# A change to a kernel

A Trainium2 kernel in Tile for eight cores. Each change is traced through the code before it is run; then its result is given, and at the end why.

## The inputs

From the reference program:

~~~python
kernel_name = 'mk_conv_preact_d2_conv_nchw32_a29c12'
~~~

The reference program's inputs, by name, type and shape, before any split over the cores:

~~~text
x: bfloat16 [16, 32, 256, 256]
L0_conv_w_c1: bfloat16 [8, 32]
L0_conv_w_c2: bfloat16 [128, 8]
L0_conv_weight1: bfloat16 [4, 32, 32, 3, 3]
L0_conv_weight2: bfloat16 [4, 32, 32, 3, 3]
L0_conv_weight3: bfloat16 [4, 32, 32, 3, 3]
L1_conv_weight: bfloat16 [32, 32, 64, 64]
L1_conv_bias: bfloat16 [32, 1, 1]
~~~

## The kernel

This version passes the check below.

~~~python
import numpy as np
from concourse import mybir, bass
from concourse.bass import RemoteDMATransfer, Dst
from concourse.libnrt import PhysicalAddress, get_dma_mask_from_physical, logical_to_physical_core_id
from concourse.kernels.custom_comms.mesh import tile_mesh_alltoall_device
BF = mybir.dt.bfloat16
F32 = mybir.dt.float32
ALU = mybir.AluOpType
ACTF = mybir.ActivationFunctionType
AX = mybir.AxisListType
GROUPS = [list(range(8))]
WP = 260
NI = 2
def input_shard_spec():
    return {"x": (("core_a", "core_b", "hbm"), None, None, None)}
def _tables():
    t = {}
    cm = np.arange(128) % 32
    p2 = np.arange(128) % 32
    t["a1"] = np.concatenate(
        [(p2[:, None] // 2 == cm[None, :] // 2) / 8.0, (p2[:, None] == np.arange(32)[None, :]) / 4.0], 1)
    t["rw"] = np.arange(128)[:, None] == 32 + np.arange(64)[None, :]
    t["id128"] = np.eye(128)
    t["i4"] = (p2[:, None] == np.arange(32)[None, :]) * 1.0
    t["m4"] = (np.arange(128)[:, None] // 32 == np.arange(4)[None, :]) * 1.0
    k = np.arange(64)
    kh = (k // 8) * 8 + (k % 2) * 4 + (k % 8) // 2 + 96
    kw = np.arange(64) + 96
    h = np.arange(256)
    ah = 2 * np.pi * ((h[:, None] * kh[None, :]) % 256) / 256
    bw = 2 * np.pi * ((h[:, None] * kw[None, :]) % 256) / 256
    f1 = np.concatenate([np.cos(ah), np.sin(ah)], 1)
    t["f1"] = f1.reshape(128, 2, 128).reshape(128, 256)
    f2c = np.concatenate([np.cos(bw), np.sin(bw)], 1)
    f2s = np.concatenate([-np.sin(bw), np.cos(bw)], 1)
    f2 = np.stack([f2c, f2s], 1).reshape(2, 128, 2, 128)
    t["f2"] = f2.transpose(1, 0, 2, 3).reshape(128, 512)
    cb = np.stack([np.cos(bw) + np.sin(bw), np.cos(bw) - np.sin(bw)], 0)
    t["cb"] = cb.transpose(2, 0, 1).reshape(64, 512)
    g = np.stack([np.cos(ah), np.sin(ah)], 0).reshape(2, 128, 2, 64)
    t["gm"] = g.transpose(0, 3, 2, 1).reshape(128, 256)
    return {n: np.ascontiguousarray(a, dtype=np.float32) for n, a in t.items()}
def kernel(tc, ins, outs):
    nc = tc.nc
    x, out = ins["x"], outs[0]
    w5 = ins["L1_conv_weight"]
    V, S, G, T = nc.vector, nc.scalar, nc.gpsimd, nc.tensor
    pid = nc.sync.partition_id()
    with tc.tile_pool(name="dram", bufs=1, space=bass.MemoryType.DRAM) as dp, \
         tc.tile_pool(name="sb", bufs=1) as sp, \
         tc.tile_pool(name="psc", bufs=3, space=bass.MemoryType.PSUM) as psc, \
         tc.tile_pool(name="psl", bufs=2, space=bass.MemoryType.PSUM) as psl:
        def conv_ps():
            return psc.tile([128, 4, 256], F32, name="cps", tag="cps")
        turn = [0]
        def l1_ps(i=0):
            turn[0] += 1
            if i and turn[0] % 2:
                return conv_ps()[:, 0:2, :].rearrange("p a b -> p (a b)")
            return psl.tile([128, 512], F32, name="lps", tag="lps")[:]
        raws = {}
        def load_rows(i, j, n):
            h = j // 32
            if j % 32 == 0:
                raws[i, h] = sp.tile([128, 32, WP], BF, name="raw", tag=f"big{i}{h}")
            v = x[i].rearrange("c (m g) w -> g c m w", g=4)
            for g in range(4):
                nc.sync.dma_start(out=raws[i, h][32 * g:32 * g + 32, j % 32:j % 32 + n, 2:258], in_=v[g, :, j:j + n, :])
        for j, n in ((0, 16), (16, 16), (32, 16), (48, 8), (56, 8)):
            load_rows(0, j, n)
        dum = sp.tile([128, 2], F32, name="dum")
        V.memset(dum[:], 1.0)
        S.activation(dum[:, 1:2], dum[:, 0:1], ACTF.Sqrt)
        tab = {n: nc.inline_tensor(a, name="tab_" + n) for n, a in _tables().items()}
        def const(n, dt, shape):
            t = sp.tile(shape, dt, name="c_" + n)
            G.dma_start(t[:], tab[n][:])
            return t
        wnat = []
        for ci, nm in enumerate(("L0_conv_weight1", "L0_conv_weight2", "L0_conv_weight3")):
            t = sp.tile([128, 288], BF, name=f"wnat{ci}")
            nc.sync.dma_start(out=t[:], in_=ins[nm].rearrange("e o c a b -> (e o) (c a b)"))
            wnat.append(t)
        biasb = sp.tile([128, 1], BF, name="biasb")
        for g in range(4):
            nc.sync.dma_start(out=biasb[32 * g:32 * g + 32, :], in_=ins["L1_conv_bias"].rearrange("o a b -> o (a b)"))
        a1 = const("a1", F32, [128, 160])
        wc1b = sp.tile([32, 8], BF, name="wc1b")
        G.dma_start(out=wc1b[:], in_=ins["L0_conv_w_c1"].rearrange("k c -> c k"))
        wc2b = sp.tile([8, 4, 32], BF, name="wc2b")
        wc2v = ins["L0_conv_w_c2"].rearrange("(o e) k -> k e o", e=4)
        for e in range(4):
            G.dma_start(out=wc2b[:, e, :], in_=wc2v[:, e, :])
        m4 = const("m4", F32, [128, 4])
        i4 = const("i4", BF, [128, 32])
        Z = sp.tile([128, 260], BF, name="Z")
        V.memset(Z[:], 0.0)
        Z4 = Z[:, 0:256].unsqueeze(1).to_broadcast([128, 4, 256])
        RX = 20
        def ring(n, r):
            t = sp.tile([128, r, WP], BF, name=n)
            if n != "xB":
                G.memset(t[:, :, 0:2], 0.0)
                G.memset(t[:, :, 258:260], 0.0)
            return t
        xB, g1, d1, g2, d2 = ring("xB", RX), ring("g1", 12), ring("d1", 12), ring("g2", 8), ring("d2", 12)
        Wc = [sp.tile([128, 3, 3, 2, 32], BF, name=f"Wc{i}") for i in range(NI)]
        for i in range(NI):
            G.memset(Wc[i][:], 0.0)
        rw = const("rw", BF, [128, 64])
        f1 = const("f1", BF, [128, 256])
        f2 = const("f2", BF, [128, 512])
        id128 = const("id128", BF, [128, 128])
        cb = const("cb", BF, [64, 512])
        gm = const("gm", BF, [128, 256])
        ND = (20, 24)
        bnst = [sp.tile([128, ND[i], 6], F32, name=f"bnst{i}") for i in range(NI)]
        acc = [sp.tile([128, 2, 8], F32, name=f"acc{i}") for i in range(NI)]
        for i in range(NI):
            V.memset(acc[i][:], 0.0)
        def bn(i, col, t, o):
            V.bn_stats(bnst[i][:, col, :], t[:, o:o + 2, 2:258])
        def sums(i, col, t, o, n):
            j1 = sp.tile([128, n, 256], BF, name="junk", tag="recv1")
            S.activation(j1[:], t[:, o:o + n, 2:258], ACTF.Copy, accum_out=acc[i][:, 0, col:col + 1])
            S.activation(j1[:], t[:, o:o + n, 2:258], ACTF.Square, accum_out=acc[i][:, 1, col:col + 1])
        gns, cbias = [], []
        def rsqrt(a):
            V.tensor_scalar(a, a, 1e-5, None, ALU.add)
            S.activation(a, a, ACTF.Sqrt)
            S.activation(dum[:, 1:2], dum[:, 0:1], ACTF.Exp)
            V.reciprocal(a, a)
        def warm(n):
            for _ in range(n):
                pj = conv_ps()
                T.matmul(pj[:, 0:2, :], id128[:], raws[0, 0][:, 0:2, 2:258], start=True, stop=True)
        def weights(i, alone=False):
            mv = sp.tile([128, 2], F32, name=f"mv{i}")
            V.bn_aggr(mv[:], bnst[i][:])
            s2 = sp.tile([128, 2], F32, name=f"s2_{i}")
            sa = sp.tile([128, 2], F32, name=f"sa_{i}")
            V.reduce_sum(sa[:], acc[i][:], axis=AX.X)
            V.tensor_tensor(s2[:, 1:2], mv[:, 0:1], mv[:, 0:1], ALU.mult)
            V.tensor_tensor(s2[:, 1:2], s2[:, 1:2], mv[:, 1:2], ALU.add)
            V.tensor_copy(s2[:, 0:1], mv[:, 0:1])
            V.tensor_scalar(s2[:], s2[:], ND[i] / 32.0, None, ALU.mult)
            V.scalar_tensor_tensor(s2[:], sa[:], 1.0 / 16384.0, s2[:], ALU.mult, ALU.add)
            yield
            ps = l1_ps()
            T.matmul(ps[:, 0:2], a1[:, 0:128], s2[:], start=True, stop=True)
            T.matmul(ps[0:32, 2:3], a1[:, 128:160], s2[:, 0:1], start=True, stop=True)
            yield
            gs = sp.tile([128, 2], F32, name=f"gs{i}")
            V.tensor_copy(gs[:], ps[:, 0:2])
            gn = sp.tile([128, 2], F32, name=f"gn{i}")
            gap = sp.tile([32, 1], F32, name=f"gap{i}")
            V.tensor_copy(gn[:, 0:1], gs[:, 0:1])
            V.tensor_tensor(gn[:, 1:2], gs[:, 0:1], gs[:, 0:1], ALU.mult)
            V.tensor_tensor(gn[:, 1:2], gs[:, 1:2], gn[:, 1:2], ALU.subtract)
            rsqrt(gn[:, 1:2])
            V.tensor_scalar(gap[:], ps[0:32, 2:3], gn[0:32, 0:1], gn[0:32, 1:2], ALU.subtract, ALU.mult)
            gns.append(gn)
            yield
            ps2 = l1_ps()
            T.matmul(ps2[0:8, 0:1], wc1[:], gap[:], start=True, stop=True)
            yield
            hT = sp.tile([8, 1], F32, name=f"hT{i}")
            V.tensor_scalar(hT[:], ps2[0:8, 0:1], 0.0, None, ALU.max)
            yield
            ps3 = l1_ps()
            for g in range(4):
                for e in range(4):
                    T.matmul(ps3[32 * g:32 * g + 32, e:e + 1], wc2[:, e], hT[:], start=True, stop=True)
            yield
            if alone:
                warm(5)
            mx = sp.tile([128, 1], F32, name=f"mx{i}")
            V.reduce_max(mx[:], ps3[:, 0:4], axis=AX.X)
            lg = sp.tile([128, 4], F32, name=f"lg{i}")
            V.tensor_scalar(lg[:], ps3[:, 0:4], mx[:], None, ALU.subtract)
            ex = sp.tile([128, 4], F32, name=f"ex{i}")
            sm = sp.tile([128, 1], F32, name=f"sm{i}")
            S.activation(ex[:], lg[:], ACTF.Exp, scale=1.0 / 30.0)
            if alone:
                edge_xb(i, 0)
                zv = Z[:, 0:2 * RX].rearrange("p (j w) -> p j w", w=2)
                V.tensor_scalar(xB[:, :, 0:2], zv, gn[:, 0:1], None, ALU.add)
                V.tensor_scalar(xB[:, :, 258:260], zv, gn[:, 0:1], None, ALU.add)
            for h in range(2):
                zv = Z[:, 0:64].rearrange("p (j w) -> p j w", w=2)
                V.tensor_scalar(raws[i, h][:, :, 0:2], zv, gn[:, 0:1], None, ALU.add)
                V.tensor_scalar(raws[i, h][:, :, 258:260], zv, gn[:, 0:1], None, ALU.add)
            V.reduce_sum(sm[:], ex[:], axis=AX.X)
            V.reciprocal(sm[:], sm[:])
            V.tensor_tensor(ex[:], ex[:], m4[:], ALU.mult)
            cf = sp.tile([128, 1], F32, name=f"cf{i}")
            V.reduce_sum(cf[:], ex[:], axis=AX.X)
            V.tensor_tensor(cf[:], cf[:], sm[:], ALU.mult)
            D = sp.tile([128, 32], BF, name=f"D{i}")
            V.tensor_scalar(D[:], i4[:], cf[:], None, ALU.mult)
            mb = sp.tile([128, 2], BF, name=f"mb{i}")
            V.tensor_copy(mb[:, 0:1], gn[:, 0:1])
            V.tensor_tensor(mb[:, 1:2], gn[:, 0:1], mb[:, 0:1], ALU.subtract)
            yield
            yield
            pw = conv_ps()
            for ci in range(3):
                wv = wnat[ci][:].rearrange("p (c k) -> p c k", k=9)
                for r in range(2):
                    for ky in range(3):
                        g = ky + r
                        for kx in range(3):
                            o = (kx * 2 + r) * 32
                            T.matmul(pw[32 * g:32 * g + 32, ci, o:o + 32], wv[:, :, ky * 3 + kx], D[:],
                                     start=True, stop=True)
            if alone:
                warm(3)
            pv = pw[:, 0:3, 0:192].rearrange("p i (k r o) -> p i k r o", k=3, r=2)
            for pr, r in ((slice(0, 96), 0), (slice(32, 64), 1), (slice(64, 128), 1)):
                V.tensor_scalar(Wc[i][pr, 0, :, r, :], pv[pr, 0, :, r, :], gn[pr, 1:2], None, ALU.mult)
            for ci in (1, 2):
                for pr, r in ((slice(0, 96), 0), (slice(32, 64), 1), (slice(64, 128), 1)):
                    S.copy(Wc[i][pr, ci, :, r, :], pv[pr, ci, :, r, :])
            yield
            yield
            pb = l1_ps()
            for half in range(2):
                for dx in range(3):
                    T.matmul(pb[64 * half:64 * half + 64, 0:2], Wc[i][:, 0, dx].rearrange("p r o -> p (r o)"), mb[:],
                             start=(dx == 0), stop=(dx == 2))
            yield
            cbi = sp.tile([128, 1], F32, name=f"cbi{i}")
            V.reduce_sum(cbi[:], pb[:, 0:2], axis=AX.X)
            V.tensor_scalar(cbi[:], cbi[:], -1.0, None, ALU.mult)
            cbias.append(cbi)
        def first_stats():
            col = 0
            for k, (j, nd, na) in enumerate(((0, 5, 6), (16, 5, 6), (32, 5, 6), (48, 3, 2), (56, 2, 4))):
                t, o = raws[0, j // 32], j % 32
                for n in range(nd):
                    bn(0, col, t, o + 2 * n)
                    col += 1
                sums(0, k, t, o + 2 * nd, na)
        bias = sp.tile([128, 1], F32, name="bias")
        nbias = sp.tile([128, 1], F32, name="nbias")
        wc1 = sp.tile([32, 8], F32, name="wc1")
        wc2 = sp.tile([8, 4, 32], F32, name="wc2")
        W2 = sp.tile([128, 4, 64, 64], BF, name="W2")
        G.memset(W2[:], 0.0)
        def build_w2(hf):
            wn = sp.tile([128, 2, 32, 64], BF, name="wn", tag="av")
            for s2 in range(2):
                for s in (2 * hf, 2 * hf + 1):
                    nc.sync.dma_start(out=wn[32 * s2:32 * s2 + 32, s % 2],
                                      in_=w5[:, :, bass.ds(pid * 8 + (4 * s2 + s), 1), :].rearrange("c o x y -> c o (x y)"))
                    if s2 or s:
                        row = 64 - pid * 8 - (4 * s2 + s)
                    else:
                        row = ((8 - pid) % 8) * 8
                    nc.sync.dma_start(out=wn[64 + 32 * s2:96 + 32 * s2, s % 2],
                                      in_=w5[:, :, bass.ds(row, 1), :].rearrange("c o x y -> c o (x y)"))
            for s2 in range(2):
                for s in (2 * hf, 2 * hf + 1):
                    G.tensor_copy(W2[32 * s2:32 * s2 + 32, s, :, 32 * s2:32 * s2 + 32],
                                  wn[32 * s2:32 * s2 + 32, s % 2].rearrange("c o y -> c y o"))
                    pr = slice(64 + 32 * s2, 96 + 32 * s2)
                    sv = wn[pr, s % 2].rearrange("c o y -> c y o")
                    G.tensor_copy(W2[pr, s, 0:1, 32 * s2:32 * s2 + 32], sv[:, 0:1, :])
                    G.tensor_copy(W2[pr, s, 1:64, 32 * s2:32 * s2 + 32], sv[:, 63:0:-1, :])
        def segs(j0, j1, *mods):
            j = j0
            while j < j1:
                n = min([j1 - j] + [m - (j + off) % m for off, m in mods])
                yield j, n
                j += n
        def load_xb(u):
            vb = x[0][:, 2:254, :].rearrange("c (m g) w -> g c m w", g=4)
            o = 4 * u % RX
            lo, hi = max(4 * u, 1), min(4 * u + 4, 64)
            if hi > lo:
                for g in range(4):
                    nc.sync.dma_start(out=xB[32 * g:32 * g + 32, o + lo - 4 * u:o + hi - 4 * u, 2:258],
                                      in_=vb[g, :, lo - 1:hi - 1, :])
            for g in range(2):
                if u == 0:
                    nc.sync.dma_start(out=xB[64 + 32 * g:96 + 32 * g, 0, 2:258], in_=x[0, :, g, :])
                if u == 16:
                    nc.sync.dma_start(out=xB[32 * g:32 * g + 32, o, 2:258], in_=x[0, :, 254 + g, :])
        def edge_xb(i, u):
            mean = gns[i][:, 0:1]
            if u == 0:
                V.tensor_scalar(xB[0:64, 0, :], Z[0:64, :], mean[0:64], None, ALU.add)
            if u == 16:
                V.tensor_scalar(xB[64:128, 64 % RX, :], Z[64:128, :], mean[64:128], None, ALU.add)
        def make_xb(i, u):
            lo, hi = max(4 * u, 1), min(4 * u + 4, 65)
            for j, n in segs(lo, hi, (-1, 32), (0, RX)):
                S.copy(xB[0:64, j % RX:j % RX + n, :], raws[i, (j - 1) // 32][64:128, (j - 1) % 32:(j - 1) % 32 + n, :])
            lo, hi = 4 * u, min(4 * u + 4, 64)
            if hi > lo:
                o = lo % RX
                V.tensor_copy(xB[64:128, o:o + hi - lo, :], raws[i, lo // 32][0:64, lo % 32:lo % 32 + hi - lo, :])
            edge_xb(i, u)
        places = []
        def piece():
            places[0]()
        def mms(i, ci, u, A, B, bmax, res=None):
            ps = conv_ps()
            for b in range(2):
                j0 = 4 * u + 2 * b
                if j0 > 64:
                    break
                if b:
                    piece()
                hi = min(j0 + 2, 65)
                ha, hb = A(max(j0, 1), hi), B(j0, min(hi, bmax + 1))
                for k in range(max(len(ha), len(hb))):
                    for dx in range(3):
                        w = Wc[i][:, ci, dx].rearrange("p r o -> p (r o)")
                        for half, hs in ((0, ha), (1, hb)):
                            if k < len(hs):
                                j, n, t, o = hs[k]
                                T.matmul(ps[64 * half:64 * half + 64, j - 4 * u:j - 4 * u + n, :], w,
                                         t[:, o:o + n, 1 + dx:257 + dx], start=(dx == 0), stop=(dx == 2 and not res))
                    if res:
                        for half, hs in ((0, ha), (1, hb)):
                            if k < len(hs):
                                j, n, t, o = hs[k]
                                t, o = res[half](j)
                                T.matmul(ps[64 * half:64 * half + 64, j - 4 * u:j - 4 * u + n, :], rw[:],
                                         t[:, o:o + n, 2:258], start=False, stop=True)
            return ps
        def src_ring(t, r, *mods):
            return lambda a, b: [(j, n, t, j % r) for j, n in segs(a, b, (0, r), *mods)]
        def src_raw(i):
            return lambda a, b: [(j, n, raws[i, (j - 1) // 32], (j - 1) % 32) for j, n in segs(a, b, (-1, 32))]
        def conv1(i, u):
            ps = mms(i, 0, u, src_raw(i), src_ring(xB, RX), 64)
            cbi = cbias[i]
            def ev(pr, j, n):
                S.activation(g1[pr, j % 12:j % 12 + n, 2:258], ps[pr, j - 4 * u:j - 4 * u + n, :], ACTF.Identity,
                             bias=cbi[pr, :])
            if u == 0:
                ev(slice(0, 128), 1, 3)
                ev(slice(96, 128), 0, 1)
                V.memset(g1[64:96, 0, 2:258], 0.0)
            elif u < 16:
                ev(slice(0, 128), 4 * u, 4)
            else:
                ev(slice(0, 96), 64, 1)
                V.memset(g1[96:128, 64 % 12, 2:258], 0.0)
            if u < 16:
                o = 4 * u % 12
                V.tensor_copy(d1[0:64, o:o + 4, :], g1[64:128, o:o + 4, :])
            for j, n in segs(max(4 * u, 1), min(4 * u + 4, 65), (0, 12), (-1, 12)):
                V.tensor_copy(d1[64:128, (j - 1) % 12:(j - 1) % 12 + n, :], g1[0:64, j % 12:j % 12 + n, :])
        def conv2(i, u):
            ps = mms(i, 1, u, src_ring(g1, 12), src_ring(d1, 12), 63)
            if u == 0:
                S.copy(g2[:, 1:4, 2:258], ps[:, 1:4, :])
                S.copy(g2[64:128, 0, 2:258], ps[64:128, 0, :])
                V.memset(g2[0:64, 0, 2:258], 0.0)
            elif u < 16:
                o = 4 * u % 8
                S.copy(g2[:, o:o + 4, 2:258], ps[:])
            else:
                S.copy(g2[0:64, 0, 2:258], ps[0:64, 0, :])
                V.memset(g2[64:128, 0, 2:258], 0.0)
            for j, n in segs(max(4 * u, 1), min(4 * u + 4, 65), (0, 8), (0, 12)):
                V.tensor_copy(d2[64:128, j % 12:j % 12 + n, :], g2[0:64, j % 8:j % 8 + n, :])
            if u < 16:
                for j, n in segs(4 * u, 4 * u + 4, (0, 8), (1, 12)):
                    V.tensor_copy(d2[0:64, (j + 1) % 12:(j + 1) % 12 + n, :], g2[64:128, j % 8:j % 8 + n, :])
        x1d = [dp.tile([32, 65, 4, 256], BF, name=f"x1d{i}", addr_space="Local") for i in range(NI)]
        st2 = [sp.tile([128, 2, 18], F32, name=f"st2_{i}") for i in range(NI)]
        for i in range(NI):
            G.memset(st2[i][:], 0.0)
        late = []
        def squares():
            while late:
                i, pr, s, t, col = late.pop(0)
                jk = sp.tile([128, 4, 256], BF, name="jk", tag="jk")
                S.activation(jk[pr, s, :], t, ACTF.Square, bias=nbias[pr, :], accum_out=st2[i][pr, 1, col:col + 1])
        def conv3(i, u, xr):
            ps = mms(i, 2, u, src_ring(d2, 12, (-1, 32)), src_ring(g2, 8, (0, RX)), 64,
                     (lambda j: (raws[i, (j - 1) // 32], (j - 1) % 32), lambda j: (xB, j % RX)))
            if not i and u + 5 < 17:
                load_xb(u + 5)
            dv = x1d[i][:].rearrange("c j g w -> g c j w")
            o = 4 * (u % 2)
            def add(pr, s, col):
                t = xr[pr, s.start + o:s.stop + o, :]
                V.scalar_tensor_tensor(t, ps[pr, s, :], bias[pr, :], Z4[pr, s, :], ALU.add, ALU.add,
                                       accum_out=st2[i][pr, 0, col:col + 1])
                late.append((i, pr, s, t, col))
            if u == 0:
                add(slice(0, 128), slice(1, 4), 0)
                add(slice(96, 128), slice(0, 1), 17)
            elif u < 16:
                add(slice(0, 128), slice(0, 4), u)
            else:
                add(slice(0, 96), slice(0, 1), 16)
            if u == 1:
                for g in range(4):
                    nc.sync.dma_start(out=dv[g, :, 1:8, :], in_=xr[32 * g:32 * g + 32, 1:8, :])
                nc.sync.dma_start(out=dv[3, :, 0, :], in_=xr[96:128, 0, :])
            elif u == 16:
                for g in range(3):
                    nc.sync.dma_start(out=dv[g, :, 64, :], in_=xr[32 * g:32 * g + 32, 0, :])
            elif u % 2 == 1:
                v = u // 2
                for g in range(4):
                    nc.sync.dma_start(out=dv[g, :, 8 * v:8 * v + 8, :], in_=xr[32 * g:32 * g + 32, :, :])
        x1T = {}
        def load_x1t(i, hc, e):
            if e == 0:
                x1T[i, hc] = sp.tile([128, 16, 2, 256], BF, name="x1T", tag=f"big{i}{hc}")
            src = x1d[i][:].rearrange("c j g w -> c (j g) w")[:, 3:259, :].rearrange("c (p t) w -> p c t w", t=2)
            nc.sync.dma_start(out=x1T[i, hc][16 * e:16 * e + 16], in_=src[16 * e:16 * e + 16, 16 * hc:16 * hc + 16])
        xrs = {}
        def conv_all(hook, end):
            for t in range(17 + 19):
                for i in range(NI):
                    s = t - 17 * i
                    if not 0 <= s < 19:
                        continue
                    if s < 17:
                        conv1(i, s)
                    piece()
                    if 2 <= s < 18:
                        conv2(i, s - 2)
                    piece()
                    squares()
                    if s >= 3 and (s - 3) % 2 == 0 and s < 19:
                        xrs[i] = sp.tile([128, 8, 256], BF, name="xr", tag="xr", bufs=2)
                    if s == 18:
                        xrs[i, 8] = sp.tile([128, 8, 256], BF, name="xr", tag="xr", bufs=2)
                    if 3 <= s:
                        conv3(i, s - 3, xrs[i])
                    if i and s + 2 < 17:
                        make_xb(i, s + 2)
                    if not i and 0 < s < 3:
                        load_xb(s + 2)
                    if not i and s == 14:
                        edge_xb(0, 16)
                    if s == 17:
                        conv2(i, 16)
                    if s == 18:
                        conv3(i, 16, xrs[i, 8])
                    piece()
                    done = (s - 4) // 2 if s < 18 else 8
                    was = (s - 5) // 2
                    for hc, first in ((0, 12), (1, 18)):
                        if s >= first:
                            for e in range(0 if s == first else was, done):
                                load_x1t(i, hc, e)
                    if i == 0 and s == 16:
                        make_xb(1, 0)
                        make_xb(1, 1)
                end(t)
                hook(t)
        r2s = {}
        def gn2(i):
            s2 = sp.tile([128, 2], F32, name=f"s22_{i}")
            V.reduce_sum(s2[:], st2[i][:], axis=AX.X)
            V.tensor_scalar(s2[:], s2[:], 1.0 / 16384.0, None, ALU.mult)
            V.tensor_tensor(s2[:, 0:1], s2[:, 0:1], bias[:], ALU.subtract)
            yield
            ps = l1_ps()
            T.matmul(ps[:, 0:2], a1[:, 0:128], s2[:], start=True, stop=True)
            yield
            gs = sp.tile([128, 2], F32, name=f"gs2{i}")
            V.tensor_copy(gs[:], ps[:, 0:2])
            r2 = sp.tile([128, 1], F32, name=f"r2{i}")
            V.tensor_tensor(r2[:], gs[:, 0:1], gs[:, 0:1], ALU.mult)
            V.tensor_tensor(r2[:], gs[:, 1:2], r2[:], ALU.subtract)
            rsqrt(r2[:])
            V.tensor_scalar(r2[:], r2[:], 1.0 / 65536.0, None, ALU.mult)
            r2s[i] = r2
        AT, spec, recv1, mixed, recv2, Tp, Vt = ({} for _ in range(7))
        def st1(i, c0):
            if c0 == 0:
                AT[i] = sp.tile([128, 2, 128, 32], BF, name="AT", tag="av")
            xt = x1T[i, c0 // 16]
            ps = l1_ps(i)
            pv = ps.rearrange("p (a c k) -> p a c k", a=2, c=2)
            for wt in range(2):
                for c in range(2):
                    for t in range(2):
                        T.matmul(pv[:, wt, c, :], xt[:, c0 % 16 + c, t, wt * 128:wt * 128 + 128],
                                 f1[:, t * 128:t * 128 + 128], start=(t == 0), stop=(t == 1))
            o = AT[i][:, :, :, c0:c0 + 2]
            iv = pv.rearrange("p a c k -> p a k c")
            if c0 % 4 == 0:
                S.copy(o, iv)
            else:
                V.tensor_copy(o, iv)
        f2v = f2[:].rearrange("p (a b f) -> p a b f", a=2, b=2)
        def st2p(i, q0):
            if q0 == 0:
                spec[i] = sp.tile([128, 8, 256], BF, name="spec", tag="spec")
            ps = l1_ps(i)
            for q in range(8):
                for e in range(2):
                    n = 0
                    for wt in range(2):
                        for cs in range(2):
                            k0 = cs * 64 + 2 * (q0 + q)
                            T.matmul(ps[64 * e:64 * e + 64, q * 64:q * 64 + 64],
                                     AT[i][:, wt, k0:k0 + 2, :].rearrange("p s c -> p (s c)"),
                                     f2v[:, wt, cs, 64 * e:64 * e + 64], start=(n == 0), stop=(n == 3))
                            n += 1
            o = spec[i][:, q0 // 4:q0 // 4 + 2, :].rearrange("p a f -> p (a f)")
            S.activation(o, ps, ACTF.Copy, scale=r2s[i][:])
        def a2a1(i):
            recv1[i] = sp.tile([128, 8, 256], BF, name="recv1", tag="recv1")
            tile_mesh_alltoall_device(tc, recv1[i][:], spec[i][:], replica_groups=GROUPS)
        def mix(i, spl):
            if spl == 0:
                mixed[i] = sp.tile([128, 8, 128], BF, name="mixed", tag="mixed")
            ps = l1_ps(i)
            pv = ps.rearrange("p (k b) -> p k b", k=64)
            for sph in range(2):
                s = spl * 2 + sph
                for kw in range(64):
                    T.matmul(pv[64 * sph:64 * sph + 64, kw, :], W2[:, s, kw, :],
                             recv1[i][:, :, s * 64 + kw], start=True, stop=True)
            V.tensor_copy(mixed[i][:, :, spl * 64:spl * 64 + 64].rearrange("p r f -> p f r"), pv)
        def a2a2(i):
            recv2[i] = sp.tile([128, 8, 128], BF, name="recv2", tag="recv2")
            tile_mesh_alltoall_device(tc, recv2[i][:], mixed[i][:], replica_groups=GROUPS)
        def tpose(i, r0):
            if r0 == 0:
                Tp[i] = sp.tile([64, 64, 32], BF, name="Tp", tag="spec")
            ps = l1_ps(i)
            for r in range(2):
                for spl in range(2):
                    n = (r * 2 + spl) * 128
                    T.matmul(ps[0:64, n:n + 128], recv2[i][:, r0 + r, spl * 64:spl * 64 + 64], id128[:],
                             start=True, stop=True)
            S.copy(Tp[i][:, r0 * 8:r0 * 8 + 16, :].rearrange("p k o -> p (k o)"), ps[0:64, :])
        def inv_a(i, o0):
            if o0 == 0:
                Vt[i] = sp.tile([128, 32, 256], BF, name="Vt", tag="av")
            ps = l1_ps(i)
            for o in range(2):
                for v in range(2):
                    T.matmul(ps[64 * v:64 * v + 64, o * 256:o * 256 + 256], Tp[i][:, :, o0 + o],
                             cb[:, v * 256:v * 256 + 256], start=True, stop=True)
            S.copy(Vt[i][:, o0:o0 + 2, :].rearrange("p o w -> p (o w)"), ps)
        def inv_b(i, o0, t):
            xt = x1T[i, o0 // 16]
            ps = l1_ps(i)
            T.matmul(ps, gm[:, t * 128:t * 128 + 128],
                     Vt[i][:, o0:o0 + 2, :].rearrange("p o w -> p (o w)"), start=True, stop=True)
            xv = xt[:, o0 % 16:o0 % 16 + 2, t, :]
            V.tensor_tensor(xv, ps.rearrange("p (o w) -> p o w", o=2), xv, ALU.add)
        def inverse(i):
            ops = []
            for n in range(18):
                if n < 16:
                    ops.append(lambda n=n: inv_a(i, 2 * n))
                if n >= 2:
                    for t in range(2):
                        ops.append(lambda n=n, t=t: inv_b(i, 2 * n - 4, t))
            return ops
        NS = 4
        rbuf = sp.tile([128, NS, 7, 512], BF, name="rbuf")
        oall = out.rearrange("(r i) c (p t) w -> i c p r (t w)", i=NI, t=2)
        oown = out.rearrange("(r i) c (p t) w -> r i p c (t w)", i=NI, t=2)
        def gather(i, c_lo, c_hi):
            def xch(c):
                return x1T[i, c // 16][:, c % 16].rearrange("p t w -> p (t w)")
            with tc.collective(replica_groups=GROUPS, shared_outs=[rbuf[:]], sems=2 * NS, alternate_barrier_sems=True) as cc:
                for arm in tc.SwitchCoreId([mybir.EngineType.Pool], n=128):
                    r = arm.logical % 8
                    phys = [logical_to_physical_core_id(arm.logical - r + s, arm.node_id_4) for s in range(8)]
                    pas = [PhysicalAddress.from_phys(p, node_id=arm.node_id_4) for p in phys]
                    if r == 0:
                        masks = [get_dma_mask_from_physical(arm.pa.phys, p) for p in phys]
                        tot = sum(bin(get_dma_mask_from_physical(p, arm.pa.phys)).count("1") for p in phys[1:])
                        free = 0xffff
                        eng = {}
                        for s in sorted(range(1, 8), key=lambda s: bin(masks[s]).count("1")):
                            e = masks[s] & free
                            eng[s] = e & -e
                            free &= ~eng[s]
                        cc.wait_entry_barrier(synchronizes=[rbuf[:]])
                        def credit(c):
                            k = c % NS
                            sem = cc.sems[NS + k]
                            cc.remote_sem_update(sem, pid=pas[1].pnc, routing_id=pas[1].rid, dma_engine_mask=eng[1],
                                                 release=[rbuf[:, k]])
                            cc.remote_dma_fused([RemoteDMATransfer(
                                dma_engine_mask=eng[s],
                                dst=Dst(rid=pas[s].rid, pnc=pas[s].pnc, write_sem=sem.sem)) for s in range(2, 8)])
                        for c in range(c_lo, c_hi):
                            k = c % NS
                            if c % 4 == 0:
                                nc.gpsimd.dma_start(out=oown[0, i][:, c:c + 4, :],
                                                    in_=x1T[i, c // 16][:, c % 16:c % 16 + 4].rearrange("p c t w -> p c (t w)"))
                            cc.wait_inc(cc.sems[k], tot, acquire=[rbuf[:, k]])
                            nc.gpsimd.dma_start(out=oall[i, c][:, 1:8, :], in_=rbuf[:, k])
                            if c - 1 >= c_lo and c - 1 + NS < c_hi:
                                credit(c - 1)
                    else:
                        mask = get_dma_mask_from_physical(arm.pa.phys, phys[0])
                        for c in range(c_lo, c_hi):
                            k = c % NS
                            if c - NS >= c_lo:
                                cc.wait_inc(cc.sems[NS + k], 1, block_collective=True)
                            cc.remote_dma(rbuf[:, k, r - 1, :], xch(c), remote_sem=cc.sems[k],
                                          pid=pas[0].pnc, routing_id=pas[0].rid, dma_engine_mask=mask)
        def schedule():
            for u in range(3):
                load_xb(u)
            first_stats()
            V.tensor_copy(wc1[:], wc1b[:])
            V.tensor_copy(wc2[:], wc2b[:])
            V.tensor_copy(bias[:], biasb[:])
            V.tensor_scalar(nbias[:], bias[:], -1.0, None, ALU.mult)
            for _ in weights(0, True):
                pass
            slots = {}
            def put(k, f):
                slots.setdefault(k, []).append(f)
            w1 = weights(1)
            for n in range(14):
                put(66 + 2 * n, lambda: next(w1, None))
            g2n = gn2(0)
            at = 112
            for n in range(3):
                put(at + 2 * n, lambda: next(g2n, None))
            at = 118
            for n in range(16):
                put(at + n // 2, lambda n=n: st1(0, 2 * n))
            at += 8
            for n in range(4):
                put(at + n, lambda n=n: st2p(0, 8 * n))
            at += 4
            put(at, lambda: a2a1(0))
            at += 10
            for n in range(2):
                put(at + n, lambda n=n: mix(0, n))
            at += 2
            put(at, lambda: a2a2(0))
            at += 9
            for n in range(4):
                put(at + n, lambda n=n: tpose(0, 2 * n))
            at += 4
            ops = inverse(0)
            for k, f in enumerate(ops):
                put(at + k // 2, f)
            put(at + len(ops) // 2, lambda: gather(0, 0, 20))
            now = [0]
            def place():
                for f in slots.pop(now[0], ()):
                    f()
                now[0] += 1
            def end(t):
                now[0] = 6 * t + 6
                for k in sorted(k for k in slots if k < now[0]):
                    for f in slots.pop(k):
                        f()
            def hook(t):
                if t in (0, 1, 3, 5):
                    load_rows(1, (t + 1) // 2 * 16, 16)
                if t in (2, 7):
                    build_w2(t // 7)
                if 3 <= t <= 10:
                    k = t - 3
                    rt, o = raws[1, k // 4], (k % 4) * 8
                    for n in range(3):
                        bn(1, 3 * k + n, rt, o + 2 * n)
                    sums(1, k, rt, o + 6, 2)
            places.append(place)
            conv_all(hook, end)
            squares()
            g2n = gn2(1)
            next(g2n, None)
            for n in range(16):
                st1(1, 2 * n)
                if n in (2, 6):
                    next(g2n, None)
            for n in range(4):
                st2p(1, 8 * n)
            a2a1(1)
            gather(0, 20, 25)
            mix(1, 0)
            mix(1, 1)
            a2a2(1)
            gather(0, 25, 32)
            for n in range(4):
                tpose(1, 2 * n)
            for f in inverse(1):
                f()
            gather(1, 0, 32)
        ET = mybir.EngineType
        with tc.manual_schedule(engines={ET.PE, ET.DVE, ET.Activation, ET.SP}):
            schedule()
~~~

## The check

Each version is built for the chip and then run in the instruction-level simulator with its race detector on. The run must end, and the outputs must be finite and agree with the reference within bounds. A version can fail by a data race, a semaphore race, a deadlock, NaN or inf, wrong values, a read of memory that it has not written, or a refusal by the build. The simulator fills memory that was never written with NaN and refuses most reads of bytes that still belong to an earlier tile. Tile gives a tile its slot at its first write; tiles of one tag take their slots in the order in which the code first writes them, while other ready work may be reordered; a deadlock over slots is found when the kernel is built. The race detector takes semaphore waits and drains, with what follows from them, as order. Queue order serves between TensorE's matmuls and transposes, except in the row-tile case below; on another engine it does not order a compute instruction's write after an earlier compute instruction's read, whatever the distance. It also counts as data races, when nothing orders them, two engines on one PSUM bank and 32-partition quadrant, reads included; two matmuls from different row tiles of one tiling mode into one bank and quadrant; and two Pool instructions in which different Q7 cores both read or both write the same 16 partitions, the cores being counted from each operand's start partition. A wait on an engine's compute instruction covers its earlier compute instructions. Most reads of SBUF or PSUM bytes last written under another tensor's name are refused, padding included.

## Change 1, to the kernel above

~~~diff
--- before.py
+++ after.py
@@ -600,7 +600,8 @@
                                 nc.gpsimd.dma_start(out=oown[0, i][:, c:c + 4, :],
                                                     in_=x1T[i, c // 16][:, c % 16:c % 16 + 4].rearrange("p c t w -> p c (t w)"))
                             cc.wait_inc(cc.sems[k], tot, acquire=[rbuf[:, k]])
-                            nc.gpsimd.dma_start(out=oall[i, c][:, 1:8, :], in_=rbuf[:, k])
+                            nc.gpsimd.dma_start(out=oall[i, c][:, 1:5, :], in_=rbuf[:, k, 0:4])
+                            nc.gpsimd.dma_start(out=oall[i, c][:, 5:8, :], in_=rbuf[:, k, 4:7])
                             if c - 1 >= c_lo and c - 1 + NS < c_hi:
                                 credit(c - 1)
                     else:
@@ -626,7 +627,7 @@
                 slots.setdefault(k, []).append(f)
             w1 = weights(1)
             for n in range(14):
-                put(66 + 2 * n, lambda: next(w1, None))
+                put(65 + 5 * n // 2, lambda: next(w1, None))
             g2n = gn2(0)
             at = 112
             for n in range(3):
@@ -651,7 +652,7 @@
             ops = inverse(0)
             for k, f in enumerate(ops):
                 put(at + k // 2, f)
-            put(at + len(ops) // 2, lambda: gather(0, 0, 20))
+            put(at + len(ops) // 2, lambda: gather(0, 0, 32))
             now = [0]
             def place():
                 for f in slots.pop(now[0], ()):
@@ -685,11 +686,9 @@
             for n in range(4):
                 st2p(1, 8 * n)
             a2a1(1)
-            gather(0, 20, 25)
             mix(1, 0)
             mix(1, 1)
             a2a2(1)
-            gather(0, 25, 32)
             for n in range(4):
                 tpose(1, 2 * n)
             for f in inverse(1):
~~~

### Trace

1. The hunks, in order.
   - `gather`, r == 0 arm: the single store of `rbuf[:, k]` into `oall[i, c][:, 1:8, :]` becomes two Pool DMAs, 1:5 from `rbuf[:, k, 0:4]` and 5:8 from `rbuf[:, k, 4:7]`.
   - `schedule`: the 14 steps of `weights(1)` move from slot `66 + 2 * n` to slot `65 + 5 * n // 2`. This touches `bnst[1]`, `acc[1]`, `gns`, `Wc[1]`, `cbias` and the `raws[1, h]` borders.
   - `gather(0, 0, 20)` becomes `gather(0, 0, 32)`.
   - `gather(0, 20, 25)` and `gather(0, 25, 32)` in the tail are removed.

2. Store split. Source shapes are [128, 4, 512] and [128, 3, 512]. Destinations r = 1..4 and 5..7 have the same extents, are disjoint, and together cover the old 1:8. Both follow `cc.wait_inc(cc.sems[k], tot, acquire=[rbuf[:, k]])`. Could the credit for slot k leave while the second store still reads? `credit(c)` passes `release=[rbuf[:, k]]`, which spans all seven rows, so both reads fall under it. The credit count per sender stays one per reuse.

3. Slots of `weights(1)`. `65 + 5 * n // 2` parses as 65 + ((5n) // 2): n = 0 gives 65, then 67, 70, 72, 75, 77, 80, 82, 85, 87, 90, 92, 95, 97. The generator has 11 yields, so the twelfth `next`, at n = 11 (slot 92), appends to `cbias`. The late end first: `conv1(1, 0)` runs at t = 17, whose first slot is 102. `make_xb(1, 0)` runs at t = 16, slots from 96, and needs `gns[1]` (third step, slot 70) and bordered `raws` (seventh step, slot 80). The late end has room.

4. The early end: is the input of the first step complete at slot 65? That step runs `V.bn_aggr(mv[:], bnst[1][:])` over all 24 columns, and `V.reduce_sum(sa[:], acc[1][:], axis=AX.X)`. The writers sit in `hook`: for 3 <= t <= 10, with k = t - 3, `bn(1, 3 * k + n, ...)`. First trip t = 3 writes columns 0 to 2; t = 6 writes 9 to 11; last trip t = 10 (k = 7) writes 21 to 23, and `sums` writes acc column 7.

5. When slot 65 is served. At t = 10 only i = 0 is active, s = 10. The preceding `end(9)` set `now[0] = 60`. The pieces in t = 10 are: inside `conv1` (b = 1) slot 60, after it 61, inside `conv2` 62, after it 63, inside `conv3` 64, and the last `piece()` 65. Then `conv_all` calls `end(t)` and afterwards `hook(t)`. Slot 65 therefore runs before `hook(10)`. With the old number, 66, the step came in t = 11, after that hook.

6. Does anything reorder the two or fill the columns? DVE is in `manual_schedule(engines={ET.PE, ET.DVE, ...})`, and the aggregate precedes the last `bn_stats` in program order, so Tile sees a write after a read, not a dependency that delays the read. `acc` has `V.memset(acc[i][:], 0.0)`, so its column 7 is a finite zero, merely incomplete. `bnst` has no memset: its only writes come through `bn`. Columns 21 to 23 of `bnst[1]`, 18 floats per partition, are unwritten when `bn_aggr` reads them. The tile has its own tag in a `bufs=1` pool, so no earlier tile supplied those bytes. The read is of never-written memory on every schedule, on every core.

7. Consequence if the read were let through: the NaN fill enters `mv[1]`, `s2`, the `a1` matmul, `gn[1]` and then the whole second image. The read itself comes before any of these.

8. Gather placement. The slot sum is 118 + 8 + 4 + 10 + 2 + 9 + 4 = 155. `inverse(0)` has 16 + 32 = 48 operations, so the gather is at 155 + 24 = 179, within t = 29 of 36. All `inv_b` operations for channels 0..31 are issued by slot 178, so channels 20..31 of `x1T[0, 1]` are final in program order. `x1T[1, *]` uses other `big` tags. With c = 0..31 and NS = 4, credits go to c = 0..27, and each sender waits 28 times; the counts match.

9. Removed calls. Channels 20..31 of image 0 are now covered by the longer call, and all cores drop the same two collectives. No wait in printed code depended on them. Interior lines of the collective helper are not printed, and nothing here rests on them.

10. Weighing. The split and the merged gather show no fault. The moved first step of `weights(1)` reads three statistics columns one hook too early, certainly, and long before any gather. The forecast is a failure by a read of never-written memory; NaN spreading from the same read is the nearest alternative label.

Verdict before the run: it reads memory that it has not written, or goes out of bounds (chance of passing: 3 in 100).

### Result

The version read memory that it had not written, or went out of bounds.

~~~text
concourse.bass_interp.WorkerFailure: Worker process crashed during simulation: 1 (exit code 1), 2 (exit code 1), 3 (exit code 1), 4 (exit code 1), 5 (exit code 1), 6 (exit code 1), 7 (exit code 1), 8 (exit code 1)
Worker 1 raised RuntimeError: Attempt to read data for sbuf tensor bnst1_188 (id: 33) accessed memory that's partially uninitialized
(The other workers' errors are in this exception's `raised`, and on stderr.)
~~~

## Trying a fix

Step 6 found it, on the slot order of step 5: `bnst1_188` is `bnst[1]`, and slot 65 reads its unwritten columns 21 to 23 before `hook(10)`. Starting at 66 supplies them and column 7 of `acc[1]`, and keeps the wider spacing; a memset would only falsify the statistics.

~~~diff
--- before.py
+++ after.py
@@ -628,5 +628,5 @@
             w1 = weights(1)
             for n in range(14):
-                put(65 + 5 * n // 2, lambda: next(w1, None))
+                put(66 + 5 * n // 2, lambda: next(w1, None))
             g2n = gn2(0)
             at = 112
~~~

Slot 66 is the first piece of t = 11, after `hook(10)`, so all 24 columns are written. `gns[1]` comes at slot 71, the borders at 81 and `cbias` at 93, before `make_xb(1, 0)` in t = 16 and `conv1(1, 0)` in t = 17. `pw` now falls inside `conv2` at slot 86, with three `cps` buffers. The merged gather and split store, unreached before, remain the main risk, since the helpers' lines are not printed. Chance of passing: 82 in 100.

The patched version passed the check.

The pass confirms that starting at slot 66 closes the fault and that the merged gather and the split store pass together; neither was tested alone, and the patched version was not run on a chip. The patch cures the fault: the aggregate now follows all its writers. It gives up only the offset of 65 and keeps the wider spacing. The forecast's worry about the helpers' unprinted lines was a stated guess that did not come true.

## Why change 1 failed

The deciding rule is the check's refusal of bytes that were never written; the order of the read and the writes comes from the code. Before the change, `66 + 2 * n` protected these lines, because its first step came in t = 11, after the last hook that fills the statistics.

A chip would be harmed: by the code, `bn_aggr` would take in three columns of arbitrary SBUF contents, and `acc[1]` would lack its last sums, so the second image's normalisation would be wrong (not run).

The trace in hindsight. The forecast before the run of change 1 was right. Steps 4 to 6 decided it: the writers' trips, slot 65 served before `hook(10)`, and a `bnst` without memset. On a recount, 65 + (5n) // 2 ends at 97 for n = 13, three columns hold 18 floats, and the gather falls at 155 + 24 = 179.

The slots in step 3 hold. `gns.append(gn)` comes in the third `next`, and n = 2 gives slot 70. The borders follow the sixth yield, so they come in the seventh `next`, and n = 6 gives slot 80.

The patched version keeps the split store and the single `gather(0, 0, 32)`. Its pass bears out steps 2, 8 and 9 in the simulator, for the two hunks together.

To carry over. When a consumer is moved to an earlier slot of a hand-numbered schedule, find which trip serves that slot and whether every hook that writes its input has run before that slot is served.
